# Attention phase: deeper score lookahead and probability ring, earlier maxima turn, new Pool/Vector split, and job-ending multiply and accumulator copy moved to the front of their step

A Trainium2 kernel in raw Bass, reviewed for correctness before it was run.

## The reference

~~~python
import numpy as np
import jax
import jax.numpy as jnp
def _softmax(x, axis=-1):
    return jax.nn.softmax(x, axis=axis)
def _gelu(x):
    return jax.nn.gelu(x, approximate=True)
def _silu(x):
    return jax.nn.silu(x)
def _sigmoid(x):
    return jax.nn.sigmoid(x)
def _layernorm(x, axis=-1, eps=1e-05):
    m = jnp.mean(x, axis=axis, keepdims=True)
    v = jnp.var(x, axis=axis, keepdims=True)
    return (x - m) / jnp.sqrt(v + eps)
def _scatter_add(tgt, idx, src, axis=0):
    return tgt.at[idx].add(src)
def _segment_sum(src, seg, n):
    return jax.ops.segment_sum(src, seg, n)
kernel_name = 'mk_sandwich_d1_jaxref_r8_72153a'
def setup_inputs(seed: int=0):
    np.random.seed(seed)
    _w = jnp.asarray
    def _L0_attn_setup():
        import jax, jax.numpy as jnp
        import numpy as np
        D_MODEL, N_HEADS, N_KV, HEAD_DIM, D_LAT = (128, 8, 2, 128, 32)
        N_REP = N_HEADS // N_KV
        B, T = (2, 256)
        key = jax.random.key(seed)
        ks = jax.random.split(key, 8)
        s = lambda fan_in: 1.0 / np.sqrt(fan_in)
        return {'x': jax.random.normal(ks[0], (B, T, D_MODEL), jnp.float32), 'wq': jax.random.normal(ks[1], (D_MODEL, N_HEADS * HEAD_DIM), jnp.float32) * s(D_MODEL), 'wk_down': jax.random.normal(ks[2], (D_MODEL, N_KV * D_LAT), jnp.float32) * s(D_MODEL), 'wv_down': jax.random.normal(ks[3], (D_MODEL, N_KV * D_LAT), jnp.float32) * s(D_MODEL), 'wk_up': jax.random.normal(ks[4], (D_LAT, HEAD_DIM), jnp.float32) * s(D_LAT), 'wv_up': jax.random.normal(ks[5], (D_LAT, HEAD_DIM), jnp.float32) * s(D_LAT), 'wo': jax.random.normal(ks[6], (N_HEADS * HEAD_DIM, D_MODEL), jnp.float32) * s(N_HEADS * HEAD_DIM)}
    _L0_attn_in = _L0_attn_setup()
    def _L0_ffn_setup():
        import jax, jax.numpy as jnp
        import numpy as np
        D_IN, D_HID = (128, 512)
        def _ternary(key, shape):
            return jax.random.randint(key, shape, -1, 2).astype(jnp.float32)
        def _tlin(x, w, s):
            return jnp.einsum('bsi,oi->bso', x, w) * s
        key = jax.random.key(seed)
        ks = jax.random.split(key, 12)
        inv = lambda fan: 1.0 / np.sqrt(fan).astype(np.float32)
        return {'x': jax.random.normal(ks[0], (4, 256, D_IN), dtype=jnp.float32), 'w1_w': _ternary(ks[1], (D_HID, D_IN)), 'w1_s': jax.random.uniform(ks[2], (D_HID,), dtype=jnp.float32) * inv(D_IN), 'w2_w': _ternary(ks[3], (D_HID, D_IN)), 'w2_s': jax.random.uniform(ks[4], (D_HID,), dtype=jnp.float32) * inv(D_IN), 'h1_w': _ternary(ks[5], (D_HID, D_HID)), 'h1_s': jax.random.uniform(ks[6], (D_HID,), dtype=jnp.float32) * inv(D_HID), 'h2_w': _ternary(ks[7], (D_HID, D_HID)), 'h2_s': jax.random.uniform(ks[8], (D_HID,), dtype=jnp.float32) * inv(D_HID), 'w3_w': _ternary(ks[9], (D_IN, D_HID)), 'w3_s': jax.random.uniform(ks[10], (D_IN,), dtype=jnp.float32) * inv(D_HID)}
    _L0_ffn_in = _L0_ffn_setup()
    _d = {'L0_attn_x': _L0_attn_in['x'], 'L0_attn_wq': _L0_attn_in['wq'], 'L0_attn_wk_down': _L0_attn_in['wk_down'], 'L0_attn_wv_down': _L0_attn_in['wv_down'], 'L0_attn_wk_up': _L0_attn_in['wk_up'], 'L0_attn_wv_up': _L0_attn_in['wv_up'], 'L0_attn_wo': _L0_attn_in['wo'], 'L0_ffn_w1_w': _L0_ffn_in['w1_w'], 'L0_ffn_w1_s': _L0_ffn_in['w1_s'], 'L0_ffn_w2_w': _L0_ffn_in['w2_w'], 'L0_ffn_w2_s': _L0_ffn_in['w2_s'], 'L0_ffn_h1_w': _L0_ffn_in['h1_w'], 'L0_ffn_h1_s': _L0_ffn_in['h1_s'], 'L0_ffn_h2_w': _L0_ffn_in['h2_w'], 'L0_ffn_h2_s': _L0_ffn_in['h2_s'], 'L0_ffn_w3_w': _L0_ffn_in['w3_w'], 'L0_ffn_w3_s': _L0_ffn_in['w3_s']}
    _x0 = _d['L0_attn_x']
    _d['L0_attn_x'] = jax.random.normal(jax.random.fold_in(jax.random.key(seed), 1), (2, 2048, 128), dtype=_x0.dtype)
    del _x0
    return _d
def reference(L0_attn_x, L0_attn_wq, L0_attn_wk_down, L0_attn_wv_down, L0_attn_wk_up, L0_attn_wv_up, L0_attn_wo, L0_ffn_w1_w, L0_ffn_w1_s, L0_ffn_w2_w, L0_ffn_w2_s, L0_ffn_h1_w, L0_ffn_h1_s, L0_ffn_h2_w, L0_ffn_h2_s, L0_ffn_w3_w, L0_ffn_w3_s):
    def _L0_attn_ref(x, wq, wk_down, wv_down, wk_up, wv_up, wo):
        import jax, jax.numpy as jnp
        import numpy as np
        D_MODEL, N_HEADS, N_KV, HEAD_DIM, D_LAT = (128, 8, 2, 128, 32)
        N_REP = N_HEADS // N_KV
        B, T = (2, 256)
        Bq, Tq, _ = x.shape
        scale = HEAD_DIM ** (-0.5)
        q = (x @ wq).reshape(Bq, Tq, N_KV, N_REP, HEAD_DIM)
        k_lat = (x @ wk_down).reshape(Bq, Tq, N_KV, D_LAT)
        v_lat = (x @ wv_down).reshape(Bq, Tq, N_KV, D_LAT)
        k = jnp.einsum('bkhl,ld->bkhd', k_lat, wk_up)
        v = jnp.einsum('bkhl,ld->bkhd', v_lat, wv_up)
        scores = jnp.einsum('bqhrd,bkhd->bhrqk', q, k) * scale
        causal = jnp.tril(jnp.ones((Tq, Tq), dtype=bool))
        scores = jnp.where(causal, scores, jnp.finfo(scores.dtype).min)
        probs = jax.nn.softmax(scores, axis=-1)
        y = jnp.einsum('bhrqk,bkhd->bqhrd', probs, v)
        y = y.reshape(Bq, Tq, N_HEADS * HEAD_DIM)
        return y @ wo
    def _L0_ffn_ref(x, w1_w, w1_s, w2_w, w2_s, h1_w, h1_s, h2_w, h2_s, w3_w, w3_s):
        import jax, jax.numpy as jnp
        import numpy as np
        D_IN, D_HID = (128, 512)
        def _ternary(key, shape):
            return jax.random.randint(key, shape, -1, 2).astype(jnp.float32)
        def _tlin(x, w, s):
            return jnp.einsum('bsi,oi->bso', x, w) * s
        h = jax.nn.silu(_tlin(x, w1_w, w1_s)) * _tlin(x, w2_w, w2_s)
        h = jax.nn.gelu(_tlin(h, h1_w, h1_s), approximate=False)
        h = jax.nn.gelu(_tlin(h, h2_w, h2_s), approximate=False)
        return _tlin(h, w3_w, w3_s)
    x = L0_attn_x
    x = x + _layernorm(_L0_attn_ref(_layernorm(x, axis=-1), L0_attn_wq, L0_attn_wk_down, L0_attn_wv_down, L0_attn_wk_up, L0_attn_wv_up, L0_attn_wo), axis=-1)
    x = x + _layernorm(_L0_ffn_ref(_layernorm(x, axis=-1), L0_ffn_w1_w, L0_ffn_w1_s, L0_ffn_w2_w, L0_ffn_w2_s, L0_ffn_h1_w, L0_ffn_h1_s, L0_ffn_h2_w, L0_ffn_h2_s, L0_ffn_w3_w, L0_ffn_w3_s), axis=-1)
    return x
_drawn_inputs = setup_inputs
def setup_inputs(seed=0):
    import zlib
    import numpy as np
    out = dict(_drawn_inputs(seed))
    spreads = {}
    factors = {}
    for name, (base, spread) in spreads.items():
        noise = np.random.default_rng([zlib.crc32(name.encode()), seed]).standard_normal(out[name].shape)
        drawn = base * np.exp(spread * noise) if base else spread * noise
        out[name] = jnp.asarray(drawn.astype(out[name].dtype))
    for name, factor in factors.items():
        out[name] = (out[name] * factor).astype(out[name].dtype)
    return out
~~~

## The kernel before

This version passed the check below.

Parts that the change does not touch are left out, as marked.

~~~python
import numpy as np
import concourse.bass as bass
from concourse import mybir
from contextlib import ExitStack
F32 = mybir.dt.float32
F32R = mybir.dt.float32r
BF16 = mybir.dt.bfloat16
F16 = mybir.dt.float16
ALU = mybir.AluOpType
ACT = mybir.ActivationFunctionType
AX = mybir.AxisListType
ds = bass.ds
P = 128
BATCH, SEQ, DM = 2, 2048, 128
TOK = BATCH * SEQ
HEADS, KV, HD, LAT = 8, 2, 128, 32
REP = HEADS // KV
HID = 512
FFN_W, FFN_COLS = {}, 0
for _name, _in, _out in (("w1", DM, HID), ("w2", DM, HID), ("h1", HID, HID), ("h2", HID, HID), ("w3", HID, DM)):
    FFN_W[_name] = (FFN_COLS, _in // 128, _out)
    FFN_COLS += _in // 128 * _out
EPS = 1e-5
GT = 512
TPG = GT // P
GROUPS = TOK // GT
QG = SEQ // GT
KT = SEQ // P
VW = LAT + 1
VPARTS = 3
VC = VPARTS * VW
SROWS = 3 * LAT
SCALE = float(HD) ** -0.5
NEG = -1e30
PSHIFT = 14.0 * float(np.log(2.0))
STORES = 2 * KV + 3
# ... lines 37 to 43 left out
def layer(nc, x, wqT, wkd, wvd, wkuT, wvuT, wo, w1T, w2T, h1T, h2T, w3T, s1, s2, sh1, sh2, s3, out):
    q_dram = nc.dram_tensor("q_parts", [2, HEADS * LAT, TOK], F32, kind="Internal").ap()
    k_dram = nc.dram_tensor("k_parts", [2, KV * LAT, TOK], F32, kind="Internal").ap()
    v_dram = nc.dram_tensor("v_parts", [P, KV, TOK // P, VC], BF16, kind="Internal").ap()
    with ExitStack() as keep:
        sb = lambda name, shape, dt: keep.enter_context(nc.sbuf_tensor(name, shape, dt))
        W = {}
# ... lines 51 to 64 left out
def prepare(nc, W, x, wqT, wkd, wvd, wkuT, wvuT, wo, w1T, w2T, h1T, h2T, w3T, s1, s2, sh1, sh2, s3,
            q_dram, k_dram, v_dram):
    with ExitStack() as ctx:
        sb = lambda name, shape, dt: ctx.enter_context(nc.sbuf_tensor(name, shape, dt))
        sem = lambda name: ctx.enter_context(nc.semaphore(name))
        psum = lambda name, shape: ctx.enter_context(nc.psum_tensor(name, shape, F32))
# ... lines 71 to 87 left out
        kl = [sb(f"kl{u}", [KV * LAT, GT], F32R) for u in range(2)]
        vp = [sb(f"vp{u}", [P, KV, TPG, VC], BF16) for u in range(2)]
        vf = [sb(f"vf{u}", [P, KV, TPG, LAT], F32) for u in range(2)]
        zeros = sb("zeros", [P, KV, TPG, LAT], F32)
# ... lines 92 to 118 left out
        with nc.Block() as block:
# ... lines 120 to 188 left out
            def _(act):
                act.sem_inc(vf_ready, 1)
                act.wait_ge(qw_ready, 1)
                act.activation(q_w[:, :, :], psA[:, :, :], ACT.Copy).then_inc(w_ready, 1)
                act.wait_ge(qw_ready, 2)
                act.activation(W["wo_eff"][:, :, :], psW[:, :, :], ACT.Copy).then_inc(w_ready, 1)
                with act.Fori(0, GROUPS // 2) as i:
                    for u in range(2):
                        j = 2 * i + u
                        act.wait_ge(t_ready, j + 1)
                        act.activation(xnT[u][:, :], psT[:, :], ACT.Copy).then_inc(xnT_ready, 1)
                        act.dma_start(xs[u][:, :, :], x[ds((j + 2) % GROUPS * GT, GT), :]
                                      .rearrange("(t p) d -> p t d", p=P)).then_inc(x_loaded[u], 16)
                        act.wait_ge(stored[u], STORES * 16 * (i + 1))
                        act.wait_ge(proj_ready, 4 * j + 1)
                        act.activation(kh[u][:, :], psK[0:KV * LAT, :], ACT.Copy).then_inc(hi_ready, 1)
                        for c in range(KV):
                            act.wait_ge(proj_ready, 4 * j + 2 + c)
                            act.activation(qh[u][:, c, :], psQ[c][:, :], ACT.Copy).then_inc(hi_ready, 1)
                        act.wait_ge(proj_ready, 4 * j + 4)
                        act.activation(vf[u][:, :, :, :], psV[:, :, :].rearrange("p t (c l) -> p c t l", c=KV),
                                       ACT.Copy).then_inc(vf_ready, 1)
            @block.vector
            def _(dve):
# ... lines 213 to 223 left out
                    for t in range(TPG):
                        last = dve.bn_stats(bst[u][:, t, :], xs[u][:, t, :])
                    last.then_inc(d1, 1)
                    dve.wait_ge(d1, 4 + j + 1)
                    dve.memset(held[:, :], 0.0)
                    for t in range(TPG):
                        last = dve.bn_aggr(mv[u][:, t, :], bst[u][:, t, :])
                    last.then_inc(mv_ready, 1)
                def normalise(j, u):
                    dve.wait_ge(mv_ready, j + 1)
                    dve.wait_ge(rstd_ready, j + 1)
                    for t in range(TPG):
                        last = dve.tensor_scalar(xn[u][:, t, :], xs[u][:, t, :], mv[u][:, t, 0:1],
                                                 rstd[u][:, t:t + 1], ALU.subtract, ALU.mult)
                    last.then_inc(xn_ready, 1)
                moments(0, 0, 0)
                normalise(0, 0)
                with dve.Fori(0, GROUPS // 2) as i:
                    for u in range(2):
                        j = 2 * i + u
                        moments(j + 1, i + u, 1 - u)
                        dve.wait_ge(hi_ready, 3 * j + 1)
                        dve.tensor_tensor(kl[u][:, :], psK[0:KV * LAT, :], kh[u][:, :].bitcast(F32), ALU.subtract)\
                           .then_inc(lo_ready, 1)
                        normalise(j + 1, 1 - u)
                        for c in range(KV):
                            dve.wait_ge(hi_ready, 3 * j + 2 + c)
                            dve.tensor_tensor(ql[u][:, c, :], psQ[c][:, :], qh[u][:, c, :].bitcast(F32),
                                              ALU.subtract).then_inc(lo_ready, 1)
            @block.tensor
            def _(pe):
                pe.wait_ge(w_loaded, 16 * 9)
                for h in range(HEADS):
                    c, r = divmod(h, REP)
                    last = pe.matmul(psA[:, c, r * LAT:(r + 1) * LAT], wq_sb[:, h, :], wku[:, :],
                                     start=True, stop=True)
                last.then_inc(qw_ready, 1)
                for c in range(KV):
                    for r in range(REP):
                        last = pe.matmul(psW[:, c, :], wvu_pad[:, r, :, :].rearrange("p a l -> p (a l)"),
                                         wo_sb[:, c * REP + r, :], start=(r == 0), stop=(r == REP - 1))
                last.then_inc(qw_ready, 1)
                pe.wait_ge(consts, 2)
                pe.wait_ge(w_ready, 1)
                with pe.Fori(0, GROUPS // 2) as i:
                    for u in range(2):
                        j = 2 * i + u
                        pe.wait_ge(xn_ready, j + 1)
                        for t in range(TPG):
                            last = pe.transpose(psT[:, t * P:(t + 1) * P], xn[u][:, t, :], W["ident"][:, :])
                        last.then_inc(t_ready, 1)
                        pe.wait_ge(xnT_ready, j + 1)
                        pe.wait_ge(lo_ready, 3 * j + 1)
                        pe.matmul(psK[0:KV * LAT, :], wkd_sb[:, :], xnT[u][:, :], start=True, stop=True)\
                          .then_inc(proj_ready, 1)
                        for c in range(KV):
                            pe.wait_ge(lo_ready, 3 * j + 2 + c)
                            pe.matmul(psQ[c][:, :], q_w[:, c, :], xnT[u][:, :], start=True, stop=True)\
                              .then_inc(proj_ready, 1)
                        pe.wait_ge(vf_ready, j + 1)
                        for t in range(TPG):
                            last = pe.matmul(psV[:, t, :], xnT[u][:, t * P:(t + 1) * P], wvd_sb[:, :],
                                             start=True, stop=True)
                        last.then_inc(proj_ready, 1)
LAG = 3
NP_BUF = 5
JOBS = BATCH * QG
LEAD = 28
TURN = 2
POOL_SHARE = 0.88
class Pair:
    def __init__(self, job, first):
        self.job, self.e, self.g = job, job // QG, job % QG
        self.tiles, at = [], 0
        for kt in (first, first + 1):
            q0 = max(0, kt - TPG * self.g) * P
            self.tiles.append((kt, q0, at, kt >= TPG * self.g))
            at += GT - q0
        self.width = at
        self.first = first == 0
        self.last = first + 2 == TPG * (self.g + 1)
PAIRS = [Pair(job, first) for job in range(JOBS) for first in range(0, TPG * (job % QG + 1), 2)]
STEPS = len(PAIRS)
TAIL = STEPS
CHUNKS = [(job, t, c, GT if c < job % QG else (t + 1) * P)
          for job in range(JOBS) for t in range(TPG) for c in range(job % QG + 1)]
NCH = len(CHUNKS)
SHARE = [[LEAD + n for n in range(NCH) if min(n // 2, STEPS) == p or (p == TAIL and n // 2 == STEPS - 1)]
         for p in range(STEPS + 1)]
SHARE[STEPS - 1] = []
def ends_job(n):
    return n % NCH == NCH - 1 or CHUNKS[(n + 1) % NCH][0] != CHUNKS[n % NCH][0]
TURNS = [[(n // NCH, CHUNKS[n % NCH][0]) for p in range(STEPS + 1) for n in SHARE[p]
          if ends_job(n) and min(p + TURN, TAIL) == step] for step in range(STEPS + 1)]
PRE_TURNS = [CHUNKS[n][0] for n in range(LEAD) if ends_job(n)]
for _step, _turns in enumerate(TURNS):
    for _ahead, _job in _turns:
        assert _step < _ahead * STEPS + min(p for p in range(STEPS) if PAIRS[p].job == _job) - LAG
def rest_columns(k):
    width = PAIRS[k % STEPS].width
    cut = int(width * POOL_SHARE) // 64 * 64
    return slice(0, cut), slice(cut, width)
def ended(p):
    return PAIRS[p].job if 0 <= p < STEPS and PAIRS[p].last else None
def ended_before(p):
    return sum(1 for m in range(p) if ended(m) is not None)
def attend(nc, W, q_dram, k_dram, v_dram):
    with ExitStack() as ctx:
        sb = lambda name, shape, dt: ctx.enter_context(nc.sbuf_tensor(name, shape, dt))
        sem = lambda name: ctx.enter_context(nc.semaphore("a_" + name))
        psum = lambda name, shape: ctx.enter_context(nc.psum_tensor(name, shape, F32))
        qs = [sb(f"qs{e}", [P, SEQ], F32R) for e in range(BATCH)]
        ks = [sb(f"ks{e}", [P, SEQ], F32R) for e in range(BATCH)]
        vs = [sb(f"vs{e}", [P, KT, VC], BF16) for e in range(BATCH)]
        prob = [sb(f"prob{n}", [P, 2 * GT], F32) for n in range(NP_BUF)]
        rest = [sb(f"rest{n}", [P, 2 * GT], F16) for n in range(NP_BUF)]
        acc_sb = [sb(f"acc_sb{n}", [VC, GT], F32) for n in range(2)]
        mask_q = sb("mask_q", [P, P], BF16)
        mask_k = sb("mask_k", [P, P], BF16)
        shift = sb("shift", [P, 1], F32)
        mpart = [sb(f"mpart{n}", [P, TPG, QG], F32) for n in range(2)]
        nmax = sb("nmax", [P, TPG], F32)
        mcols = sb("mcols", [P, TPG, P], BF16)
        sums = sb("sums", [P, TPG, VW], F32)
        rden = sb("rden", [P, TPG], F32)
        s_max = [psum(f"s_max{n}", [P, GT]) for n in range(2)]
        s_t = [psum(f"s_t{n}", [P, 2 * GT]) for n in range(2)]
        acc = psum("acc", [P, GT])
        misc = psum("misc", [P, TPG, P])
        turned_max = misc[:, :, :].rearrange("p t q -> p (t q)").bitcast(BF16)[:, 0:GT]
        qk_loaded = [sem(f"qk_loaded{e}") for e in range(BATCH)]
        v_loaded = [sem(f"v_loaded{e}") for e in range(BATCH)]
        consts = sem("consts")
        pool_chain = sem("pool_chain")
# ... lines 358 to 368 left out
        rest_dve = sem("rest_dve")
        pv_done = sem("pv_done")
        acc_copied = sem("acc_copied")
        sums_ready = sem("sums_ready")
        y_chain = sem("y_chain")
        y_read = sem("y_read")
        y_done = sem("y_done")
        FREE_MAX, FREE_ST, FREE_P, FREE_ACC, FREE_Y = 2, 2, NP_BUF, 1, 1
        def turns(p, h, last):
            return [(job, (h + ahead) * JOBS + job) for ahead, job in TURNS[p] if not (ahead and last)]
        def share(p, last):
            return [n for n in SHARE[p] if not (last and n >= NCH)]
        def pair_at(k, last):
            return None if last and k >= STEPS else k
        def heads(body):
            def run(eng):
# ... lines 385 to 388 left out
        def take_rest(eng, k, number, columns, done):
            n = k % NP_BUF
            eng.wait_ge(exp_done, FREE_ST + number + 1)
            eng.tensor_tensor(rest[n][:, columns], prob[n][:, columns],
                              prob[n][:, :].bitcast(BF16)[:, 1::2][:, columns], ALU.subtract).then_inc(done, 1)
        with nc.Block() as block:
            @block.sync
            def _(sp):
                def load_qk(h, e):
                    tok = slice(e * SEQ, (e + 1) * SEQ)
                    for n, part in enumerate((0, 0, 1)):
                        sp.dma_start(qs[e][n * LAT:(n + 1) * LAT, :].bitcast(F32),
                                     q_dram[part, ds(h * LAT, LAT), tok]).then_inc(qk_loaded[e], 16)
                    for n, part in enumerate((0, 1, 0)):
                        sp.dma_start(ks[e][n * LAT:(n + 1) * LAT, :].bitcast(F32),
                                     k_dram[part, ds(h // REP * LAT, LAT), tok]).then_inc(qk_loaded[e], 16)
                def load_v(h, e):
                    sp.dma_start(vs[e][:, :, :], v_dram[:, ds(h // REP, 1), e * KT:(e + 1) * KT, :]
                                 .rearrange("p o t c -> p (o t) c")).then_inc(v_loaded[e], 16)
                for e in range(BATCH):
                    load_qk(0, e)
                for e in range(BATCH):
                    load_v(0, e)
                with sp.Fori(0, HEADS - 1) as h:
                    for e in range(BATCH):
                        sp.wait_ge(st_ready, h * STEPS + STEPS // BATCH * (e + 1))
                        load_qk(h + 1, e)
                        sp.wait_ge(pv_done, FREE_P + h * STEPS + STEPS // BATCH * (e + 1))
                        load_v(h + 1, e)
            @block.gpsimd
            def _(pool):
                link = Chain(pool, pool_chain)
                link(pool.memset(mask_q[:, :], 0.0))
                link(pool.affine_select(out=mask_q[:, :], in_=mask_q[:, :], compare_op=ALU.is_ge, fill=NEG,
                                        base=0, pattern=[[-1, P]], channel_multiplier=1))
                link(pool.memset(mask_k[:, :], 0.0))
                link(pool.affine_select(out=mask_k[:, :], in_=mask_k[:, :], compare_op=ALU.is_ge, fill=NEG,
                                        base=0, pattern=[[1, P]], channel_multiplier=-1))
                pool.sem_inc(consts, 1)
                for k in range(LAG):
                    take_rest(pool, k, k, rest_columns(k)[0], rest_pool)
                def body(h, last):
                    for p in range(STEPS):
                        k = pair_at(p + LAG, last)
                        if k is not None:
                            take_rest(pool, k, h * STEPS + k, rest_columns(k)[0], rest_pool)
                        if p == 2:
                            pool.wait_ge(w_hi_ready, h + 1)
                            part = ds(h * (FFN_COLS // HEADS), FFN_COLS // HEADS)
                            pool.tensor_tensor(W["w_lo"][:, part], W["w_raw"][:, part],
                                               W["w_hi"][:, part].bitcast(F32), ALU.subtract)\
                                .then_inc(w_lo_ready, 1)
                heads(body)(pool)
            @block.scalar
            def _(act):
                act.sem_inc(exp_done, FREE_ST)
                act.sem_inc(acc_copied, FREE_ACC)
                def mrow(job, number):
                    e, g = divmod(job, QG)
                    act.wait_ge(turn_ready, number + 1)
                    act.activation(qs[e][SROWS:P, g * GT:(g + 1) * GT], turned_max[SROWS:P, :], ACT.Copy)\
                       .then_inc(mrow_ready, 1)
                def exponentials(k, number):
                    width = PAIRS[k % STEPS].width
                    act.wait_ge(st_ready, number + 1)
                    act.wait_ge(pv_done, number + 1)
                    act.activation(prob[k % NP_BUF][:, 0:width], s_t[k % 2][:, 0:width], ACT.Exp,
                                   bias=shift[:, 0:1], scale=SCALE).then_inc(exp_done, 1)
                def body(h, last):
                    for p in range(STEPS + 1):
                        if p < STEPS and (k := pair_at(p + LAG, last)) is not None:
                            exponentials(k, h * STEPS + k)
                        for job, number in turns(p, h, last):
                            mrow(job, number)
                        if (job := ended(p)) is not None:
                            act.wait_ge(pv_done, FREE_P + h * STEPS + p + 1)
                            act.activation(acc_sb[job % 2][:, :], acc[0:VC, :], ACT.Copy).then_inc(acc_copied, 1)
                        if p == 0:
                            part = ds(h * (FFN_COLS // HEADS), FFN_COLS // HEADS)
                            act.activation(W["w_hi"][:, part], W["w_raw"][:, part], ACT.Copy)\
                               .then_inc(w_hi_ready, 1)
                act.wait_ge(consts, 2)
                for job in PRE_TURNS:
                    mrow(job, job)
                for k in range(LAG):
                    exponentials(k, k)
                heads(body)(act)
            @block.vector
            def _(dve):
                for e in range(BATCH):
                    dve.memset(ks[e][SROWS:P, :].bitcast(F32), 0.0).then_inc(dve_start, 1)
                dve.memset(mcols[:, :, :], 0.0)
                dve.memset(shift[:, :], PSHIFT).then_inc(dve_start, 1)
                dve.wait_ge(dve_start, 3)
                for e in range(BATCH):
                    dve.memset(ks[e][SROWS:SROWS + 2, :].bitcast(F32), 1.0).then_inc(dve_start, 1)
                dve.wait_ge(dve_start, 5)
                dve.sem_inc(consts, 1)
                dve.sem_inc(max_done, FREE_MAX)
                dve.sem_inc(y_read, FREE_Y)
                def maximum(n, h):
                    job, t, c, width = CHUNKS[n % NCH]
                    number = h * NCH + n
                    dve.wait_ge(smax_ready, number + 1)
                    dve.reduce_max(mpart[job % 2][:, t, c:c + 1], s_max[n % 2][:, 0:width], AX.X)\
                       .then_inc(max_done, 1)
                    if ends_job(n):
                        jn = (h + n // NCH) * JOBS + job
                        dve.wait_ge(max_done, FREE_MAX + number + 1)
                        link = Chain(dve, nmax_chain, 2 * jn)
                        link(dve.tensor_reduce(nmax[:, :], mpart[job % 2][:, :, 0:job % QG + 1], AX.X, ALU.max,
                                               negate=True))
                        if not (isinstance(jn, int) and jn == 0):
                            dve.wait_ge(turn_ready, jn)
                        link(dve.tensor_copy(mcols[:, :, SROWS], nmax[:, :]))
                        dve.tensor_tensor(mcols[:, :, SROWS + 1], nmax[:, :], mcols[:, :, SROWS], ALU.subtract)\
                           .then_inc(nmax_ready, 1)
                def weigh(job, h):
                    e, g = divmod(job, QG)
                    number = h * JOBS + job
                    dve.wait_ge(sums_ready, number + 1)
                    link = Chain(dve, y_chain, 2 * number)
                    dve.tensor_reduce(sums[:, :, :], misc[:, :, 0:VC].rearrange("p t (n c) -> p t c n", n=VPARTS),
                                      AX.X, ALU.add).then_inc(y_read, 1)
                    dve.wait_ge(y_read, FREE_Y + number + 1)
                    link(dve.reciprocal(rden[:, :], sums[:, :, LAT]))
                    link(dve.tensor_tensor(W["y"][:, e * KT + g * TPG:e * KT + (g + 1) * TPG, ds(h * LAT, LAT)],
                                           sums[:, :, 0:LAT], rden[:, :].unsqueeze(2).to_broadcast([P, TPG, LAT]),
                                           ALU.mult))
                def body(h, last):
                    for p in range(STEPS + 1):
                        for n in share(p, last):
                            maximum(n, h)
                        if p < STEPS:
                            k = pair_at(p + LAG - 1, last)
                            if k is not None:
                                take_rest(dve, k, h * STEPS + k, rest_columns(k)[1], rest_dve)
                        if (job := ended(p - 1)) is not None:
                            weigh(job, h)
                for n in range(LEAD):
                    maximum(n, 0)
                for k in range(LAG - 1):
                    take_rest(dve, k, k, rest_columns(k)[1], rest_dve)
                heads(body)(dve)
            @block.tensor
            def _(pe):
                pe.sem_inc(pv_done, FREE_P)
                def scores_q(n, h):
                    job, t, c, width = CHUNKS[n % NCH]
                    e, g = divmod(job, QG)
                    number = h * NCH + n
                    if n % NCH in (0, NCH // BATCH):
                        pe.wait_ge(qk_loaded[e], 6 * 16 * (h + n // NCH + 1))
                    pe.wait_ge(max_done, number + 1)
                    bank = s_max[n % 2]
                    diagonal = c == g
                    q = (g * TPG + t) * P
                    last = pe.matmul(bank[:, 0:width], qs[e][0:SROWS, q:q + P],
                                     ks[e][0:SROWS, c * GT:c * GT + width], start=True, stop=not diagonal)
                    if diagonal:
                        last = pe.matmul(bank[:, width - P:width], W["identb"][:, :], mask_q[:, :],
                                         start=False, stop=True)
                    last.then_inc(smax_ready, 1)
                def scores_k(k, number, h):
                    pair = PAIRS[k % STEPS]
                    if pair.first:
                        pe.wait_ge(mrow_ready, (h + k // STEPS) * JOBS + pair.job + 1)
                    pe.wait_ge(exp_done, number + 1)
                    for kt, q0, at, diagonal in pair.tiles:
                        width = GT - q0
                        last = pe.matmul(s_t[k % 2][:, at:at + width], ks[pair.e][:, kt * P:(kt + 1) * P],
                                         qs[pair.e][:, pair.g * GT + q0:(pair.g + 1) * GT],
                                         start=True, stop=not diagonal)
                        if diagonal:
                            last = pe.matmul(s_t[k % 2][:, at:at + P], W["identb"][:, :], mask_k[:, :],
                                             start=False, stop=True)
                    last.then_inc(st_ready, 1)
                def turn_maxima(number, folded):
                    pe.wait_ge(nmax_ready, number + 1)
                    pe.wait_ge(y_read, FREE_Y + folded)
                    if not (isinstance(number, int) and number == 0):
                        pe.wait_ge(mrow_ready, number)
                    for t in range(TPG):
                        last = pe.transpose(turned_max[:, t * P:(t + 1) * P], mcols[:, t, :], W["identb"][:, :])
                    last.then_inc(turn_ready, 1)
                def turn_sums(job, number, turned):
                    pe.wait_ge(acc_copied, FREE_ACC + number + 1)
                    pe.wait_ge(y_read, FREE_Y + number)
                    pe.wait_ge(mrow_ready, turned)
                    for t in range(TPG):
                        last = pe.transpose(misc[:, t, 0:VC], acc_sb[job % 2][:, t * P:(t + 1) * P],
                                            W["ident"][0:VC, 0:VC])
                    last.then_inc(sums_ready, 1)
                def multiply(p, h):
                    pair = PAIRS[p]
                    if p in (0, STEPS // BATCH):
                        pe.wait_ge(v_loaded[pair.e], 16 * (h + 1))
                    if pair.first:
                        pe.wait_ge(acc_copied, FREE_ACC + h * JOBS + pair.job)
                    pe.wait_ge(rest_dve, h * STEPS + p + 1)
                    pe.wait_ge(rest_pool, h * STEPS + p + 1)
                    high = prob[p % NP_BUF][:, :].bitcast(BF16)[:, 1::2]
                    for half, (kt, q0, at, _) in enumerate(pair.tiles):
                        v = vs[pair.e][:, kt, :]
                        pe.matmul(acc[0:VC, q0:GT], v, high[:, at:at + GT - q0],
                                  start=(pair.first and half == 0), stop=False)
                        last = pe.matmul(acc[0:VC, q0:GT], v, rest[p % NP_BUF][:, at:at + GT - q0],
                                         start=False, stop=pair.last and half == 1)
                    last.then_inc(pv_done, 1)
                def body(h, last):
                    turned = len(PRE_TURNS) + h * JOBS
                    for p in range(STEPS + 1):
                        chunks = share(p, last)
                        if chunks:
                            scores_q(chunks[0], h)
                        if p < STEPS and (k := pair_at(p + LAG, last)) is not None:
                            scores_k(k, h * STEPS + k, h)
                        for n in chunks[1:]:
                            scores_q(n, h)
                        if (job := ended(p - 1)) is not None:
                            turn_sums(job, h * JOBS + job, turned)
                        for _, number in turns(p, h, last):
                            turn_maxima(number, h * JOBS + ended_before(p))
                            turned = turned + 1
                        if p < STEPS:
                            multiply(p, h)
                pe.wait_ge(consts, 2)
                for n in range(LEAD + TURN):
                    if n < LEAD:
                        scores_q(n, 0)
                    if n >= TURN and ends_job(n - TURN):
                        turn_maxima(CHUNKS[n - TURN][0], 0)
                for k in range(LAG):
                    scores_k(k, k, 0)
                heads(body)(pe)
def finish(nc, W, x, out):
    with ExitStack() as ctx:
        sb = lambda name, shape, dt: ctx.enter_context(nc.sbuf_tensor(name, shape, dt))
        sem = lambda name: ctx.enter_context(nc.semaphore("f_" + name))
        psum = lambda name, shape: ctx.enter_context(nc.psum_tensor(name, shape, F32))
        MT = HID // P
        two = range(2)
        xs = [sb(f"f_xs{u}", [P, TPG, DM], F32) for u in two]
        ys = [sb(f"f_ys{u}", [P, TPG, HEADS * LAT], F32) for u in two]
        yT = sb("f_yT", [P, KV, GT], F32)
        stats = {n: sb(f"f_stats_{n}", [P, TPG, 6], F32) for n in "abo"}
        mv = {n: sb(f"f_mv_{n}", [P, TPG, 2], F32) for n in "abo"}
        ve = {n: sb(f"f_ve_{n}", [P, TPG], F32) for n in "abo"}
        rstd = {n: sb(f"f_rstd_{n}", [P, TPG], F32) for n in "abo"}
        nrm = sb("f_nrm", [P, TPG, DM], F32)
        x1 = [sb(f"f_x1{u}", [P, TPG, DM], F32) for u in two]
        xn = sb("f_xn", [P, TPG, DM], F32)
        xh = [sb(f"f_xh{u}", [P, GT], F32R) for u in two]
        xl = [sb(f"f_xl{u}", [P, GT], F32R) for u in two]
        sg = [sb(f"f_sg{n}", [P, GT], F32) for n in two]
        full = [sb(f"f_full{n}", [P, GT], F32) for n in two]
        hi = [sb(f"f_hi{n}", [P, MT, GT], F32R) for n in two]
        lo = [sb(f"f_lo{n}", [P, MT, GT], F32R) for n in two]
        oT = sb("f_oT", [P, GT], F32)
        held = sb("f_held", [P, 1], F32)
        on = [sb(f"f_on{u}", [P, TPG, DM], F32) for u in two]
        res = [sb(f"f_res{u}", [P, TPG, DM], F32) for u in two]
        ring = [psum(f"f_ring{n}", [P, GT]) for n in range(4)]
        psY = [psum(f"f_psY{c}", [P, TPG, P]) for c in range(KV)]
        psX = psum("f_psX", [P, TPG, DM])
        psN = psum("f_psN", [P, GT])
        loaded = [sem(f"loaded{u}") for u in two]
        y_turned, yT_ready, ao_ready = sem("y_turned"), sem("yT_ready"), sem("ao_ready")
        st = {n: sem(f"stats_{n}") for n in "abo"}
        mv_ready = {n: sem(f"mv_ready_{n}") for n in "abo"}
        rs = {n: sem(f"rstd_{n}") for n in "abo"}
        pc = {n: sem(f"pool_{n}") for n in "abo"}
        nrm_ready, x1_ready, xn_ready = sem("nrm_ready"), sem("x1_ready"), sem("xn_ready")
        n_turned, xh_ready, xl_ready = sem("n_turned"), sem("xh_ready"), sem("xl_ready")
        in_ready, silu_done, prod_done = sem("in_ready"), sem("silu_done"), sem("prod_done")
        hid_ready, gelu_done, hi_ready, lo_ready = sem("hid_ready"), sem("gelu_done"), sem("hi_ready"), sem("lo_ready")
        o_ready, oT_ready, o_turned, on_ready = sem("o_ready"), sem("oT_ready"), sem("o_turned"), sem("on_ready")
        res_ready = sem("res_ready")
        stored = [sem(f"stored{u}") for u in two]
        LAYERS = 3
        PARTS = LAYERS * MT
        def groups(eng, body):
            with eng.Fori(0, GROUPS // 2) as i:
                for u in two:
                    body(i, 2 * i + u, u)
        with nc.Block() as block:
            @block.sync
            def _(sp):
                def load(j, u):
# ... lines 678 to 716 left out
            def _(act):
                act.sem_inc(oT_ready, 1)
                def y_out(j):
                    for c in range(KV):
                        act.wait_ge(y_turned, KV * j + c + 1)
                        act.activation(yT[:, c, :], psY[c][:, :, :].rearrange("p t q -> p (t q)"), ACT.Copy)\
                           .then_inc(yT_ready, 1)
                def n_out(j, u):
                    act.wait_ge(n_turned, j + 1)
                    act.activation(xh[u][:, :], psN[:, :], ACT.Copy).then_inc(xh_ready, 1)
                y_out(0)
                n_out(0, 0)
                def body(i, j, u):
                    def high(m):
                        act.wait_ge(prod_done, MT * j + m + 1)
                        act.activation(hi[0][:, m, :], full[m % 2][:, :], ACT.Copy).then_inc(hi_ready, 1)
                    for m in range(MT):
                        act.wait_ge(in_ready, 2 * (MT * j + m) + 1)
# ... lines 735 to 751 left out
                    act.wait_ge(o_ready, j + 1)
                    act.activation(oT[:, :], ring[0][:, :], ACT.Copy, scale=W["s3"][:, 0:1]).then_inc(oT_ready, 1)
                    n_out(j + 1, 1 - u)
                groups(act, body)
# ... lines 756 to 822 left out
            def _(pe):
# ... lines 824 to 851 left out
                def body(i, j, u):
# ... lines 853 to 864 left out
                    for layer, w in ((1, "h1"), (2, "h2")):
                        for m in range(MT):
                            if layer == 1 and m in (0, 2):
                                pe.wait_ge(prod_done, MT * j + 3 + m // 2)
                            for k in range(MT):
# ... lines 870 to 889 left out
def kernel(L0_attn_x, L0_attn_wq, L0_attn_wk_down, L0_attn_wv_down, L0_attn_wk_up, L0_attn_wv_up, L0_attn_wo,
# ... lines 891 to 905 left out
    aps = {n: nc.dram_tensor("in_" + n, a.shape, F32, kind="ExternalInput").ap() for n, a in ins.items()}
    out = nc.dram_tensor("out_0", (TOK, DM), F32, kind="ExternalOutput").ap()
# ... lines 908 to 911 left out
~~~

## The change

The change gives the attention pipeline more slack. Scores and exponentials run four pairs ahead instead of three, over six `prob`/`rest` buffers instead of five, and the running maxima are turned one step after their last chunk. At a step that ends a job, TensorE issues the closing `multiply` first and ScalarE copies `acc` out before the next exponential, so the next job's accumulation waits less. The residual subtraction moves slightly from GpSimd to VectorE with a share of 0.85.

~~~diff
--- before.py
+++ after.py
@@ -284,14 +284,14 @@
                         for t in range(TPG):
                             last = pe.matmul(psV[:, t, :], xnT[u][:, t * P:(t + 1) * P], wvd_sb[:, :],
                                              start=True, stop=True)
                         last.then_inc(proj_ready, 1)
-LAG = 3
-NP_BUF = 5
+LAG = 4
+NP_BUF = 6
 JOBS = BATCH * QG
 LEAD = 28
-TURN = 2
-POOL_SHARE = 0.88
+TURN = 1
+POOL_SHARE = 0.85
 class Pair:
     def __init__(self, job, first):
         self.job, self.e, self.g = job, job // QG, job % QG
         self.tiles, at = [], 0
@@ -455,15 +455,15 @@
                     act.activation(prob[k % NP_BUF][:, 0:width], s_t[k % 2][:, 0:width], ACT.Exp,
                                    bias=shift[:, 0:1], scale=SCALE).then_inc(exp_done, 1)
                 def body(h, last):
                     for p in range(STEPS + 1):
+                        if (job := ended(p)) is not None:
+                            act.wait_ge(pv_done, FREE_P + h * STEPS + p + 1)
+                            act.activation(acc_sb[job % 2][:, :], acc[0:VC, :], ACT.Copy).then_inc(acc_copied, 1)
                         if p < STEPS and (k := pair_at(p + LAG, last)) is not None:
                             exponentials(k, h * STEPS + k)
                         for job, number in turns(p, h, last):
                             mrow(job, number)
-                        if (job := ended(p)) is not None:
-                            act.wait_ge(pv_done, FREE_P + h * STEPS + p + 1)
-                            act.activation(acc_sb[job % 2][:, :], acc[0:VC, :], ACT.Copy).then_inc(acc_copied, 1)
                         if p == 0:
                             part = ds(h * (FFN_COLS // HEADS), FFN_COLS // HEADS)
                             act.activation(W["w_hi"][:, part], W["w_raw"][:, part], ACT.Copy)\
                                .then_inc(w_hi_ready, 1)
@@ -598,8 +598,10 @@
                 def body(h, last):
                     turned = len(PRE_TURNS) + h * JOBS
                     for p in range(STEPS + 1):
                         chunks = share(p, last)
+                        if ended(p) is not None:
+                            multiply(p, h)
                         if chunks:
                             scores_q(chunks[0], h)
                         if p < STEPS and (k := pair_at(p + LAG, last)) is not None:
                             scores_k(k, h * STEPS + k, h)
@@ -609,9 +611,9 @@
                             turn_sums(job, h * JOBS + job, turned)
                         for _, number in turns(p, h, last):
                             turn_maxima(number, h * JOBS + ended_before(p))
                             turned = turned + 1
-                        if p < STEPS:
+                        if p < STEPS and ended(p) is None:
                             multiply(p, h)
                 pe.wait_ge(consts, 2)
                 for n in range(LEAD + TURN):
                     if n < LEAD:
~~~

## The check

The check is the build for the chip, then a run in the instruction-level simulator with its race detector on. The run must end, and the outputs must be finite and agree with the reference within bounds. The ways it can end:

A. it passes
B. a data race: two accesses to the same memory (SBUF, PSUM or DRAM) that nothing orders, a PSUM bank conflict among them
C. a semaphore race: a wait that different increments can meet, or an increment or clear that is not ordered with a wait and can change what the wait sees
D. deadlock or hang: instructions wait on each other for ever, whether the build finds the cycle, the simulator stops, or the run times out
E. NaN or inf turns up in an output or on the way
F. wrong values: finite, but they differ from the reference by more than the check allows
G. a read of memory that was never written or still holds another tile's data, or an access out of bounds
H. the build refuses the kernel: no space, an operand or instruction that the hardware rules do not allow, or a check of the builder such as low-precision accumulation
I. the chip stops the program with an error

## The review, before the run

**Sizes.** `STEPS` = 2·(2+4+6+8) = 40, `NCH` = 80, `JOBS` = 8. One more `prob` plus `rest` pair costs 6 KiB per partition. The attention phase then holds about 80 KiB, beside about 100 KiB of visible `W`, which is inside SBUF. PSUM is unchanged at 2 + 4 + 1 + 1 = 8 banks.

**Turn schedule.** With `TURN = 1` the turns fall at steps 6, 8, 12, 18, 26, 28, 32 and 38. The assert limits with `LAG = 4` are 8, 16, 18, 22, 28, 36, 38 and 42, so all hold. In the prologue, `turn_maxima` for job 0 follows `scores_q(4)`, and its maximum needs only chunk 3. Safe.

**Reordered step.** At an ending step p, `multiply(p)` needs the rests of p. GpSimd made its part at step p-4 and VectorE at p-3, and neither needs PE work from step p. ScalarE's copy waits `pv_done >= FREE_P + h*STEPS + p + 1`, which that multiply supplies. The exponential behind it needs `scores_k(p+4)`, which PE issues without needing that exponential. No cycle found.

**`acc`, `acc_sb`, `misc`.** The next job's first multiply waits on `acc_copied`. `turn_sums` waits on `acc_copied`, `y_read` and `mrow_ready`. At the coinciding steps 6, 12, 26 and 32 the folded count includes the job just turned, and VectorE can reach its `weigh`. Safe.

**Loads.** `st_ready` 20 and 40 now come at steps 15 and 35. The last `scores_q` reads of each batch are at steps 5 and 25. Safe.

**`s_t`.** The index is `k % 2` and 40 is even. `scores_k` waits for the exponential two back. Safe.

**`prob` and `rest` within one head.** Exponential number N waits `pv_done >= N + 1` with a credit of 6, so multiply N-6 is done. That matches a ring of six while the slot is N mod 6.

**`prob` and `rest` across heads: least trusted.** The slot is not taken from the running number.
- `exponentials` writes `prob[k % NP_BUF]` and `take_rest` uses `n = k % NP_BUF`. Here k = p + LAG on ScalarE and GpSimd runs to 43 inside a head.
- `multiply` reads `prob[p % NP_BUF]` and `rest[p % NP_BUF]`, with p restarting at 0.
- The old ring had 40 % 5 = 0, so k = 40 and the next head's p = 0 shared slot 0. Now 40 % 6 = 4.
- Pairs 40, 41, 42 and 43 are written by ScalarE and GpSimd to slots 4, 5, 0 and 1. The next head's multiplies 0 to 3 read slots 0, 1, 2 and 3.

The ordering fails along with the values.
- Multiply number 40 waits `rest_pool >= 41`, so only GpSimd's rests 0 to 40 are complete. It reads `rest[0]`, columns 0:896.
- GpSimd's rest number 42 writes `rest[0]`, columns 0:832. It needs only exponential 42.
- PE's preceding `scores_k(4)` waits `exp_done >= 45`, which covers exponential 42 but not GpSimd's subtraction after it. Nothing orders that write against the matmul read.
- The VectorE part of rest 42 is covered indirectly, because `scores_q` waits on later maxima. The GpSimd part has no such path.
- Exponential 44 (k = 4) overwrites `prob[4]` after multiply 38. GpSimd's rest 40 reads `prob[4]`, and neither `st_ready >= 45` nor `pv_done >= 45` implies that it has finished. This is a second unordered pair.
- Multiply 42 reads slot 2, which still holds pair 38 of the previous head, so the values would be wrong even with lucky timing.

Head 0 is clean; the fault starts where head 0 hands over to head 1. No visible line asserts `STEPS % NP_BUF == 0`, and no semaphore covers the shifted slots. The race detector should report the conflict before the outputs are compared.

**Numerics and operands.** The new share cuts widths 1024, 896 and 384 at 832, 704 and 320. Both parts are non-empty and the dtypes are unchanged. Safe.

**Chances.** A 3%, B 81%, C 2%, D 2%, E 1%, F 8%, G 1%, H 2%, I 0%.

Forecast: B

## The result

The version failed with a data race.

~~~text
RaceCondition: Single-core race (core 0)
READ(rest0) without proper synchronization with prior op WRITE(rest0) which is Pool instruction #118, but this READ is only synchronized with Pool instructions through #116.
Prior Instruction I-854 :  PL TensorTensor wait:S[a_exp_done]>=R[Pool_tmp_851] out=[dt.float16@rest0_set:[[1024, 128], [1, 832]]] in=[dt.float32@prob0_set:[[1024, 128], [1, 832]], dt.bfloat16@prob0_set+1:[[2048, 128], [2, 832]]] op=AluOpType.subtract  update:S[a_rest_pool]++1
Current Instruction I-2627 :  PE Matmult out=[dt.float32@acc_set:[[512, 99], [1, 512]]] in=[dt.float16@rest0_set:[[1024, 128], [1, 512]], dt.bfloat16@vs0_set:[[1584, 128], [1, 99]]] start_tensor_calc=False stop_tensor_calc=False tile_size=(128, 128) tile_position=(0, 0) 
~~~

## The repair

A later version passed the same check. Against the failing version:

~~~diff
--- before.py
+++ after.py
@@ -280,23 +280,23 @@
                             pe.wait_ge(lo_ready, 3 * j + 2 + c)
                             pe.matmul(psQ[c][:, :], q_w[:, c, :], xnT[u][:, :], start=True, stop=True)\
                               .then_inc(proj_ready, 1)
                         pe.wait_ge(vf_ready, j + 1)
                         for t in range(TPG):
                             last = pe.matmul(psV[:, t, :], xnT[u][:, t * P:(t + 1) * P], wvd_sb[:, :],
                                              start=True, stop=True)
                         last.then_inc(proj_ready, 1)
 LAG = 4
-NP_BUF = 6
+NP_BUF = 8
 JOBS = BATCH * QG
 LEAD = 28
 TURN = 1
-POOL_SHARE = 0.85
+POOL_SHARE = 0.88
 class Pair:
     def __init__(self, job, first):
         self.job, self.e, self.g = job, job // QG, job % QG
         self.tiles, at = [], 0
         for kt in (first, first + 1):
             q0 = max(0, kt - TPG * self.g) * P
             self.tiles.append((kt, q0, at, kt >= TPG * self.g))
             at += GT - q0
         self.width = at
~~~

## Which parts matter

Each of these was run through the same check:

- only the part of the repair at lines 289 to 289 (from `NP_BUF = 6`) of the failing version: passed the check
- only the part of the repair at lines 293 to 293 (from `POOL_SHARE = 0.85`) of the failing version: failed with a data race, as before

## Why

The cause is `NP_BUF = 6` together with slot indices that restart at every head. `exponentials` writes `prob[k % NP_BUF]`, and `take_rest` uses `n = k % NP_BUF`, where k on ScalarE and GpSimd is `p + LAG` and reaches 39 + 4 = 43 inside one head. `multiply` reads `prob[p % NP_BUF]` and `rest[p % NP_BUF]`, with p back at 0 in the next head.

Pair k = 40 of one head is pair p = 0 of the next. The two names give the same slot only if `STEPS` is a multiple of `NP_BUF`. `STEPS` is 2·(2+4+6+8) = 40. The earlier ring had 40 % 5 = 0, but 40 % 6 = 4. Running pairs 40, 41, 42 and 43 are therefore written by ScalarE and GpSimd to slots 4, 5, 0 and 1, while the next head's first four multiplies read slots 0, 1, 2 and 3.

The message fits the first handover, from head 0 to head 1.

- The write is GpSimd's rest of running pair 42, made at p = 38. It goes to slot 42 % 6 = 0. `PAIRS[2]` is 1024 wide, and int(1024·0.85)//64·64 = 832, which is the width printed for `rest0_set`.
- The read is `multiply(0, h)`, running number 40. Its first tile is 512 wide and uses `vs0`, as printed. It is the second matmul of that half, with `start=False`.
- That multiply waits `pe.wait_ge(rest_pool, h * STEPS + p + 1)`, which is 41, so rests 0 to 40 are known to be complete. Rest 42 lies two further on, which matches "Pool instruction #118" against "only synchronized with Pool instructions through #116".

The semaphore arithmetic goes by running number and is consistent. The slot arithmetic is not, so a correct count guards the wrong buffer.

By the code the values would be wrong as well. PE's `scores_k(4)`, issued earlier in the same step as this multiply, waits `exp_done` at 45, so exponential 42 has already filled `prob[0]`. Multiply 40 would then use pair 42's probabilities. Multiply 42 would read slot 2, which still holds pair 38.

The repair line that matters is `NP_BUF = 8`. Since 40 % 8 = 0, the slot equals the running number modulo 8 across every head. `FREE_P` is `NP_BUF`, so the `pv_done` credit grows with the ring. Each exponential again waits for the multiply that last read its slot, and each rest follows its own exponential. This cures the fault: producer and consumer now name the same buffer. Run alone, this line passed.

`POOL_SHARE = 0.88` has nothing to do with the fault. Run alone, it failed with a data race as before. The repair keeps `LAG = 4`, `TURN = 1` and the moved `multiply` and accumulator copy, and it passes, so those parts of the change are not faults in themselves.

The evidence does not settle whether `NP_BUF = 5` would hold with `LAG = 4` (not run). It also does not show whether the checker would report the other unordered pair that the review named, GpSimd's rest 40 reading `prob[4]` while exponential 44 overwrites it. The message does not print the loop trip; the first handover is inferred because the code shows no such conflict before it.

## On a chip

Yes, by the code: from the second head on, the first four multiplies read slots that hold other pairs' probabilities, so the attention output would be wrong, with nothing shown that would raise an error. The unordered write adds timing-dependent contents, because the engines run in parallel and only semaphores order them, as the Trainium skill's "Trainium Architecture — The Big Picture" states. No chip run is shown.

## The review in hindsight

The review was right in both letter and cause. The deciding step was to compare the two index expressions at the point where p restarts: "The old ring had 40 % 5 = 0, so k = 40 and the next head's p = 0 shared slot 0. Now 40 % 6 = 4."

It did not stop at wrong values. It asked what the counts order, and found "Multiply number 40 waits `rest_pool >= 41`" against GpSimd's rest 42 writing `rest[0]`, columns 0:832. The tool reported exactly that write and that reader. Closing the indirect path through `scores_k(4)`, which covers the exponential but not the GpSimd subtraction after it, is what separated a data race from merely wrong values.

The review also checked the turn schedule, the reordered job-ending step and the new share and found no fault in them. The passing repair keeps the first two, and `NP_BUF = 8` passed alone with the share still at 0.85.

## What to carry to other kernels

When a ring's depth changes, check that the slot index continues across the outer loop: if slots come from an index that restarts each trip while items carry over, check that the trip length is a multiple of the depth. A prefetch that runs past the end of a trip makes this visible, because one item is then named two ways, here k = 40 and p = 0. Where an item carries over the end of a trip and is named two ways, semaphore counts by running number do not protect a buffer chosen by a local index unless the two agree modulo the depth. An assertion such as `STEPS % NP_BUF == 0` would state the condition (not run).
